# xDeepFM-style recommender: embedding gather, compressed interaction layers, three-layer head

A Trainium2 kernel in raw Bass, and a series of changes to it. Each change is traced through the code, then its result is given.

The batch is handled in 16 blocks of 64 samples: GpSimd gathers embedding rows, TensorE transposes them into `xk` PSUM buffers, and ScalarE copies them to `x0T`. The sync queue writes `x0T` to a DRAM scratch and loads it back as `x0_stack`, `x0_rot` and `spread`. VectorE forms the pairwise products in four rotating `prod` slots, ScalarE rounds split tiles into `hi`, GpSimd or VectorE forms `lo`, and TensorE contracts them into `acc`, from which ScalarE evacuates `xk` and the direct outputs. One step runs layers 1 and 2 of block n and layer 0 of block n + 1, with 47 tiles in `ORDER`; a prologue of seven tiles does layer 0 of block 0. All cross-engine order comes from counting semaphores; `reached` computes the thresholds that count tiles.

## The inputs

The reference program's inputs, by name, type and shape:

~~~text
dense_ctx: float32 [1024, 16]
ids: int32 [1024, 39]
tbl_0: float32 [1250, 16]
tbl_1: float32 [1250, 16]
tbl_2: float32 [12500, 16]
tbl_3: float32 [1000, 16]
tbl_4: float32 [12500, 16]
tbl_5: float32 [1000, 16]
tbl_6: float32 [1000, 16]
tbl_7: float32 [1250, 16]
tbl_8: float32 [1000, 16]
tbl_9: float32 [12500, 16]
tbl_10: float32 [1250, 16]
tbl_11: float32 [1250, 16]
tbl_12: float32 [1000, 16]
tbl_13: float32 [12500, 16]
tbl_14: float32 [1000, 16]
tbl_15: float32 [1000, 16]
tbl_16: float32 [12500, 16]
tbl_17: float32 [1250, 16]
tbl_18: float32 [1000, 16]
tbl_19: float32 [1250, 16]
tbl_20: float32 [12500, 16]
tbl_21: float32 [125000, 16]
tbl_22: float32 [1000, 16]
tbl_23: float32 [12500, 16]
tbl_24: float32 [12500, 16]
tbl_25: float32 [1250, 16]
tbl_26: float32 [12500, 16]
tbl_27: float32 [1250, 16]
tbl_28: float32 [12500, 16]
tbl_29: float32 [125000, 16]
tbl_30: float32 [125000, 16]
tbl_31: float32 [12500, 16]
tbl_32: float32 [125000, 16]
tbl_33: float32 [125000, 16]
tbl_34: float32 [1250, 16]
tbl_35: float32 [12500, 16]
tbl_36: float32 [125000, 16]
tbl_37: float32 [125000, 16]
tbl_38: float32 [12500, 16]
W_top1: float32 [272, 512]
b_top1: float32 [512]
W_top2: float32 [512, 256]
b_top2: float32 [256]
W_top3: float32 [256, 1]
L0_rec_w0: float32 [39, 39, 128]
L0_rec_w1: float32 [39, 64, 128]
L0_rec_w2: float32 [39, 64, 128]
L0_rec_b0: float32 [128]
L0_rec_b1: float32 [128]
L0_rec_b2: float32 [128]
~~~

## The kernel

This version passes the check below.

~~~python
import concourse.bass as bass
from concourse import mybir
from contextlib import ExitStack
BATCH, FIELDS, DIM = 1024, 39, 16
LAYER = 128
NEXT = LAYER // 2
BLOCK = 64
BLOCKS = BATCH // BLOCK
COLS = BLOCK * DIM
BANK = 512
PAIRS = (FIELDS + 1) // 2
SHIFTS = FIELDS // 2 + 1
PER = 3
T0 = -(-SHIFTS // PER)
T1 = -(-FIELDS * NEXT // 128)
ROWS0 = PER * FIELDS
LAST0 = (SHIFTS - PER * (T0 - 1)) * FIELDS
SROWS = FIELDS + SHIFTS - 1
COPIES = 8
STEP = 2 * T1 + T0
QUADS = T1 // 4
TOP1, TOP2 = 512, 256
HALF = DIM // 2
KINDS = ["GFDGFFF", "GFDGF" * 4, "GFDGF" * 4]
TILES = [len(k) for k in KINDS]
SPLITS = [[t for t, k in enumerate(ks) if k != "F"] for ks in KINDS]
FULLS = [[t for t, k in enumerate(ks) if k == "F"] for ks in KINDS]
SPLIT_AT = [0, len(SPLITS[0]), len(SPLITS[0]) + len(SPLITS[1])]
FULL_AT = [0, len(FULLS[0]), len(FULLS[0]) + len(FULLS[1])]
N_SPLIT = sum(map(len, SPLITS))
N_FULL = sum(map(len, FULLS))
PRODS, PARTS = 4, 3
ORDER = [(1, t) for t in range(T1)] + [(0, t) for t in range(T0)] + [(2, t) for t in range(T1)]
L1, L0, L2 = 0, T1, T1 + T0
KIND = [KINDS[l][t] for l, t in ORDER]
def rows(l, t):
    if l == 0:
        return ROWS0 if t < T0 - 1 else LAST0
    return 128 if t < T1 - 1 else FIELDS * NEXT - 128 * (T1 - 1)
PROLOGUE = -1
LAST = BLOCKS - 1
def is_step(n, m):
    return isinstance(n, int) and n == m
def executed(n):
    js = range(L0, L2) if is_step(n, PROLOGUE) else range(STEP)
    return [j for j in js if not (is_step(n, LAST) and L0 <= j < L2)]
def reached(n, j, kinds):
    of_step = sum(k in kinds for k in KIND)
    if is_step(n, PROLOGUE):
        return sum(KIND[i] in kinds for i in range(L0, j + 1))
    prologue = sum(k in kinds for k in KINDS[0])
    if j < 0:
        return n * of_step + prologue - sum(k in kinds for k in KIND[STEP + j + 1:])
    return n * of_step + prologue + sum(KIND[i] in kinds for i in executed(n) if i <= j)
def earlier(n, j):
    return [i for i in reversed(executed(n)) if i < j] + list(range(-1, -STEP - 1, -1))
def product_slot(j):
    return j % PRODS
def product_before(n, j):
    return next(i for i in earlier(n, j) if product_slot(i % STEP) == product_slot(j))
def part_slot(j):
    return sum(k != "F" for k in KIND[:j]) % PARTS
def parts_before(n, j):
    return next(i for i in earlier(n, j) if KIND[i] != "F" and part_slot(i % STEP) == part_slot(j))
def build(nc, ids, base, table, w0, w0t, w1, w2, b0, b1, b2, dense, wt1, bt1, wt2, bt2, wt3, out):
    f32, f32r, i32 = mybir.dt.float32, mybir.dt.float32r, mybir.dt.int32
    ALU = mybir.AluOpType
    ACT = mybir.ActivationFunctionType
    AX = mybir.AxisListType
    scratch = nc.dram_tensor("x0_scratch", [BLOCKS, SROWS, COPIES, COLS], f32, kind="Internal").ap()
    ROW = COPIES * COLS
    with ExitStack() as ctx:
        def sb(name, shape, dt=f32):
            return ctx.enter_context(nc.sbuf_tensor(name, shape, dt))
        def ps(name):
            return ctx.enter_context(nc.psum_tensor(name, [128, COLS], f32))
        def sem(name):
            return ctx.enter_context(nc.semaphore(name))
        rows_idx = sb("rows_idx", [128, BLOCKS * PAIRS], i32)
        base_sb = sb("base_sb", [128, BLOCKS * PAIRS], i32)
        block_idx = [sb(f"block_idx{p}", [128, PAIRS], i32) for p in range(2)]
        emb = [sb(f"emb{p}", [128, PAIRS * DIM]) for p in range(2)]
        ident = sb("ident", [128, 128])
        x0T = sb("x0T", [PAIRS, 2, COLS])
        x0_stack = sb("x0_stack", [ROWS0, COLS])
        x0_rot = sb("x0_rot", [128, T0, COLS])
        spread = sb("spread", [128, T1, COLS])
        prod = sb("prod", [128, PRODS, COLS])
        hi = sb("hi", [128, PARTS, COLS], f32r)
        lo = sb("lo", [128, PARTS, COLS], f32r)
        direct01 = sb("direct01", [128, COLS])
        direct2 = sb("direct2", [128, COLS])
        logit01 = sb("logit01", [128, BLOCK + BATCH])
        logit2 = sb("logit2", [128, BLOCK + BATCH])
        wfull = sb("wfull", [128, N_FULL, LAYER])
        whi = sb("whi", [128, N_SPLIT, LAYER], f32r)
        wlo = sb("wlo", [128, N_SPLIT, LAYER], f32r)
        bias = sb("bias", [LAYER, 3])
        wt3_sb = sb("wt3_sb", [128, TOP2 // 128])
        bt1_sb = sb("bt1_sb", [128, TOP1 // 128])
        bt2_sb = sb("bt2_sb", [128, TOP2 // 128])
        acc = [ps("acc0"), ps("acc1")]
        xk = [ps("xk0"), ps("xk1")]
        STAGED = 5
        stage = spread[:, T1 - STAGED:T1, :].rearrange("p t c -> p (t c)").rearrange("p (w s) -> p w s", s=LAYER)
        w_stage = stage[:, 0:N_SPLIT, :]
        w0f_stage = stage[:, N_SPLIT:N_SPLIT + len(FULLS[0]), :]
        w0t_stage = stage[:, N_SPLIT + len(FULLS[0]):N_SPLIT + len(FULLS[0]) + T0, :]
        wt1_sb = x0_rot[:, 0, :].rearrange("p (t n) -> p t n", n=TOP1)
        wt2_sb = x0_rot[:, 1, :].rearrange("p (t n) -> p t n", n=TOP2)
        dense_sb = x0_rot[0:DIM, 2, 0:BATCH]
        wt1d_sb = x0_rot[0:DIM, 3, 0:TOP1]
        top1 = spread[:, 0:TOP1 // 128, :]
        top2 = spread[:, TOP1 // 128:TOP1 // 128 + TOP2 // 128, :]
        y_sb = spread[0:1, 6, :]
        ids_loaded = sem("ids_loaded")
        idx_added = sem("idx_added")
        idx_ready = sem("idx_ready")
        rows_gathered = [sem(f"rows_gathered{p}") for p in range(2)]
        ident_zero = sem("ident_zero")
        ident_ready = sem("ident_ready")
        half_transposed = sem("half_transposed")
        half_copied = sem("half_copied")
        first_written = sem("first_written")
        replicas_written = sem("replicas_written")
        pairs_loaded = sem("pairs_loaded")
        spread_loaded = [sem(f"spread_loaded{q}") for q in range(QUADS)]
        w0_loaded = sem("w0_loaded")
        w0_cleared = sem("w0_cleared")
        w0_summed = sem("w0_summed")
        w12_loaded = sem("w12_loaded")
        whi_ready = sem("whi_ready")
        wlo_ready = sem("wlo_ready")
        top_loaded = sem("top_loaded")
        bias_loaded = sem("bias_loaded")
        product_ready = sem("product_ready")
        hi_ready = sem("hi_ready")
        lo_ready_d = sem("lo_ready_d")
        lo_ready_g = sem("lo_ready_g")
        tile_used = sem("tile_used")
        z_evacuated = [sem(f"z{l}_evacuated") for l in range(3)]
        direct2_cleared = sem("direct2_cleared")
        direct01_summed = sem("direct01_summed")
        direct2_summed = sem("direct2_summed")
        top1_done = sem("top1_done")
        top1_ready = sem("top1_ready")
        top2_done = sem("top2_done")
        top2_ready = sem("top2_ready")
        y_done = sem("y_done")
        y_ready = sem("y_ready")
        y_stored = sem("y_stored")
        block = ctx.enter_context(nc.Block())
        def each_step(eng, step):
            with eng.Fori(0, BLOCKS // 2 - 1) as g:
                step(2 * g, 0)
                step(2 * g + 1, 1)
            step(LAST - 1, 0)
            step(LAST, 1)
        def past_end(n, ahead):
            return isinstance(n, int) and n + ahead > LAST
        def accumulator(l, parity):
            return acc[1 - parity if l == 0 else parity]
        @block.sync
        def _(sp):
            def load_weights():
                n = len(SPLITS[0])
                sp.dma_start(w_stage[0:ROWS0, 0:n, :], w0[:, 0:n, :]).then_inc(w0_loaded, 16)
                sp.dma_start(w0f_stage[0:ROWS0, 0:len(FULLS[0]) - 1, :], w0[:, n:T0 - 1, :]).then_inc(w0_loaded, 16)
                sp.dma_start(w0f_stage[0:LAST0, len(FULLS[0]) - 1, :], w0[0:LAST0, T0 - 1, :]).then_inc(w0_loaded, 16)
                sp.dma_start(w0t_stage[0:ROWS0, 1:T0 - 1, :], w0t[:, 1:T0 - 1, :]).then_inc(w0_loaded, 16)
                sp.dma_start(w0t_stage[0:LAST0, T0 - 1, :], w0t[0:LAST0, T0 - 1, :]).then_inc(w0_loaded, 16)
                sp.wait_ge(w0_cleared, 1)
                sp.dma_start(w0t_stage[FIELDS:ROWS0, 0, :], w0t[FIELDS:ROWS0, 0, :]).then_inc(w0_loaded, 16)
                for l, b in enumerate((b0, b1, b2)):
                    sp.dma_start(bias[:, l:l + 1], b).then_inc(bias_loaded, 16)
                for l, w in ((1, w1), (2, w2)):
                    n, f = len(SPLITS[l]), len(FULLS[l]) - 1
                    sp.dma_start(w_stage[:, SPLIT_AT[l]:SPLIT_AT[l] + n, :],
                                 w[0:n * 128, :].rearrange("(t p) s -> p t s", p=128)).then_inc(w12_loaded, 16)
                    sp.dma_start(wfull[:, FULL_AT[l]:FULL_AT[l] + f, :],
                                 w[n * 128:(n + f) * 128, :].rearrange("(t p) s -> p t s", p=128)
                                 ).then_inc(w12_loaded, 16)
                    sp.dma_start(wfull[0:rows(l, T1 - 1), FULL_AT[l] + f, :],
                                 w[(n + f) * 128:FIELDS * NEXT, :]).then_inc(w12_loaded, 16)
            def load_top():
                sp.dma_start(wt1_sb[0:NEXT, 0, :], wt1[NEXT:2 * NEXT, :]).then_inc(top_loaded, 16)
                sp.dma_start(wt1_sb[NEXT:128, 0, :], wt1[0:NEXT, :]).then_inc(top_loaded, 16)
                sp.dma_start(wt1_sb[:, 1, :], wt1[128:256, :]).then_inc(top_loaded, 16)
                sp.dma_start(wt1d_sb, wt1[256:256 + DIM, :]).then_inc(top_loaded, 16)
                sp.dma_start(wt2_sb, wt2.rearrange("(t p) n -> p t n", p=128)).then_inc(top_loaded, 16)
                sp.dma_start(wt3_sb[:, :], wt3).then_inc(top_loaded, 16)
                sp.dma_start(bt1_sb[:, :], bt1).then_inc(top_loaded, 16)
                sp.dma_start(bt2_sb[:, :], bt2).then_inc(top_loaded, 16)
                sp.dma_start(dense_sb, dense).then_inc(top_loaded, 16)
            def write_scratch(m):
                sp.wait_ge(half_copied, 2 * m + 2)
                sp.nop(nofuse=True)
                for p in range(2):
                    sp.dma_start(scratch[m, p * PAIRS:(p + 1) * PAIRS, 0, :], x0T[:, p, :]).then_inc(first_written, 16)
                sp.dma_start(scratch[m, FIELDS + 1:SROWS, 0, :],
                             x0T[1:SROWS - FIELDS, 0, :]).then_inc(first_written, 16)
                for p in range(2):
                    sp.dma_start(scratch[m, p * PAIRS:(p + 1) * PAIRS, 1:COPIES, :],
                                 x0T[:, p:p + 1, :].to_broadcast([PAIRS, COPIES - 1, COLS])
                                 ).then_inc(replicas_written, 16)
            def scratch_ap(m, offset, dims):
                return bass.AP(scratch.tensor, m * (SROWS * ROW) + offset, dims)
            def load_pairs(m):
                sp.wait_ge(first_written, 48 * m + 48)
                sp.nop(nofuse=True)
                for r in range(PER):
                    tiles = T0 if PER * (T0 - 1) + r < SHIFTS else T0 - 1
                    sp.dma_start(x0_stack[r * FIELDS:(r + 1) * FIELDS, :],
                                 scratch_ap(m, 0, [[ROW, FIELDS], [1, COLS]])).then_inc(pairs_loaded, 16)
                    sp.dma_start(x0_rot[r * FIELDS:(r + 1) * FIELDS, 0:tiles, :],
                                 scratch_ap(m, r * ROW, [[ROW, FIELDS], [PER * ROW, tiles], [1, COLS]])
                                 ).then_inc(pairs_loaded, 16)
            def load_spread(m, t):
                n = rows(1, t) // (128 // (2 * COPIES))
                sp.dma_start(spread[0:rows(1, t), t, :],
                             scratch_ap(m, 2 * t * ROW, [[COLS, n], [0, 128 // (2 * COPIES)], [1, COLS]])
                             ).then_inc(spread_loaded[t // 4], 16)
            sp.dma_start(rows_idx[:, :], ids).then_inc(ids_loaded, 16)
            sp.dma_start(base_sb[:, :], base).then_inc(ids_loaded, 16)
            load_weights()
            write_scratch(0)
            load_pairs(0)
            sp.wait_ge(replicas_written, 32)
            for t in range(T1):
                if t == T1 - STAGED:
                    sp.wait_ge(wlo_ready, 3)
                load_spread(0, t)
            write_scratch(1)
            sp.wait_ge(product_ready, T0)
            load_pairs(1)
            def step(n, parity):
                if not past_end(n, 2):
                    write_scratch(n + 2)
                    sp.wait_ge(product_ready, reached(n, L0 + T0 - 1, "FDG"))
                    load_pairs(n + 2)
                elif not past_end(n, 1):
                    sp.wait_ge(product_ready, reached(n, L0 + T0 - 1, "FDG"))
                    load_top()
                if not past_end(n, 1):
                    sp.wait_ge(replicas_written, 32 * n + 64)
                    sp.nop(nofuse=True)
                    for t in range(T1):
                        sp.wait_ge(product_ready, reached(n, L2 + t, "FDG"))
                        load_spread(n + 1, t)
            each_step(sp, step)
            sp.wait_ge(y_ready, 2)
            sp.dma_start(out.rearrange("b o -> o b"), y_sb).then_inc(y_stored, 16)
            sp.wait_ge(y_stored, 16)
        @block.gpsimd
        def _(pool):
            def take_indices(m, parity, reuse=True):
                if reuse:
                    pool.wait_ge(rows_gathered[parity], 8 * PAIRS * (m - parity))
                pool.nop(nofuse=True)
                nc.gpsimd.tensor_copy(block_idx[parity][:, :], rows_idx[:, bass.ds(m * PAIRS, PAIRS)]
                                      ).then_inc(idx_ready, 1)
                pool.wait_ge(idx_ready, m + 1)
                if reuse:
                    pool.wait_ge(half_transposed, 2 * m - 2)
                pool.nop(nofuse=True)
            def gather(parity, start, stop):
                for i in range(start, stop):
                    pool.indirect_dma_start(
                        out=emb[parity][:, i * DIM:(i + 1) * DIM], out_offset=None, in_=table,
                        in_offset=bass.IndirectOffsetOnAxis(ap=block_idx[parity][:, i:i + 1], axis=0),
                    ).then_inc(rows_gathered[parity], 16)
            def subtract(n, j):
                r = rows(*ORDER[j])
                pool.wait_ge(hi_ready, reached(n, j, "DG"))
                nc.gpsimd.tensor_tensor(lo[0:r, part_slot(j), :], prod[0:r, product_slot(j), :],
                                        hi[0:r, part_slot(j), :].bitcast(f32), ALU.subtract).then_inc(lo_ready_g, 1)
            nc.gpsimd.memset(ident[:, :], 0.0).then_inc(ident_zero, 1)
            pool.wait_ge(ids_loaded, 32)
            nc.gpsimd.tensor_tensor(rows_idx[:, :], rows_idx[:, :], base_sb[:, :], ALU.add).then_inc(idx_added, 1)
            pool.wait_ge(idx_added, 1)
            take_indices(0, 0, reuse=False)
            gather(0, 0, PAIRS)
            pool.wait_ge(ident_zero, 1)
            nc.gpsimd.affine_select(out=ident[:, :], in_=ident[:, :], compare_op=ALU.not_equal, fill=1.0, base=0,
                                    pattern=[[-1, 128]], channel_multiplier=1).then_inc(ident_ready, 1)
            take_indices(1, 1, reuse=False)
            gather(1, 0, PAIRS // 2)
            at = PAIRS // 2
            for t in range(T0):
                if KINDS[0][t] == "G":
                    subtract(PROLOGUE, L0 + t)
                    gather(1, at, at + 2)
                    at += 2
            gather(1, at, PAIRS)
            take_indices(2, 0)
            def layer(n, at, kinds, m=None, parity=0, start=0, stop=0):
                tiles = [t for t, k in enumerate(kinds) if k == "G"]
                for i, t in enumerate(tiles):
                    subtract(n, at + t)
                    if m is not None:
                        gather(parity, start + i * (stop - start) // len(tiles),
                               start + (i + 1) * (stop - start) // len(tiles))
            layer(0, L1, KINDS[1], 2, 0, 0, PAIRS)
            layer(0, L0, KINDS[0])
            def step(n, parity):
                half = PAIRS // 2
                m = None if past_end(n, 3) else n + 3
                if m is not None:
                    take_indices(m, 1 - parity)
                layer(n, L2, KINDS[2], m, 1 - parity, 0, half)
                if not past_end(n, 1):
                    layer(n + 1, L1, KINDS[1], m, 1 - parity, half, PAIRS)
                if not past_end(n, 2):
                    layer(n + 1, L0, KINDS[0])
            with pool.Fori(0, (BLOCKS - 3) // 2) as g:
                step(2 * g, 0)
                step(2 * g + 1, 1)
            for n in range((BLOCKS - 3) // 2 * 2, BLOCKS):
                step(n, n % 2)
        @block.scalar
        def _(act):
            def copy_half(m, half, source, reuse=True):
                act.wait_ge(half_transposed, 2 * m + half + 1)
                if half == 0 and reuse:
                    act.wait_ge(first_written, 48 * m)
                    act.wait_ge(replicas_written, 32 * m)
                dst = x0T[:, :, half * HALF * BLOCK:(half + 1) * HALF * BLOCK].rearrange("i p (d s) -> i p d s", s=BLOCK)
                src = source[0:PAIRS, :].rearrange("i (d p s) -> i p d s", p=2, s=BLOCK)
                nc.scalar.activation(dst, src, ACT.Copy).then_inc(half_copied, 1)
            def relu(dst, src, l, first, last):
                return nc.scalar.activation(dst, src, ACT.Relu, bias=bias[first:last, l:l + 1])
            def evacuate(l, m, z, done, copied=None, reuse=True):
                if copied is not None:
                    act.wait_ge(half_copied, copied)
                act.wait_ge(tile_used, done)
                if l == 0:
                    relu(xk[0][0:NEXT, :], z[0:NEXT, :], 0, 0, NEXT)
                    relu(xk[0][NEXT:128, :], z[0:NEXT, :], 0, 0, NEXT)
                    if reuse:
                        act.wait_ge(direct01_summed, m)
                    last = relu(direct01[NEXT:128, :], z[NEXT:128, :], 0, NEXT, 128)
                elif l == 1:
                    relu(xk[1][0:NEXT, :], z[NEXT:128, :], 1, NEXT, 128)
                    relu(xk[1][NEXT:128, :], z[NEXT:128, :], 1, NEXT, 128)
                    last = relu(direct01[0:NEXT, :], z[0:NEXT, :], 1, 0, NEXT)
                else:
                    act.wait_ge(direct2_summed, m + 1)
                    last = relu(direct2[:, :], z[:, :], 2, 0, 128)
                last.then_inc(z_evacuated[l], 1)
            def round_hi(n, start, stop):
                for j in range(start, stop):
                    if KIND[j] != "F":
                        r = rows(*ORDER[j])
                        act.wait_ge(product_ready, reached(n, j, "FDG"))
                        if not is_step(n, PROLOGUE):
                            act.wait_ge(tile_used, reached(n, parts_before(n, j), "FDG"))
                        nc.scalar.activation(hi[0:r, part_slot(j), :], prod[0:r, product_slot(j), :],
                                             ACT.Copy).then_inc(hi_ready, 1)
            act.sem_inc(z_evacuated[2], 1)
            for l in range(3):
                act.wait_ge((w0_summed, w12_loaded, w12_loaded)[l], (1, 96, 96)[l])
                n, r = len(SPLITS[l]), rows(l, 0)
                nc.scalar.activation(whi[0:r, SPLIT_AT[l]:SPLIT_AT[l] + n, :],
                                     w_stage[0:r, SPLIT_AT[l]:SPLIT_AT[l] + n, :], ACT.Copy).then_inc(whi_ready, 1)
            act.wait_ge(bias_loaded, 48)
            copy_half(0, 0, xk[0], reuse=False)
            copy_half(0, 1, xk[0])
            round_hi(PROLOGUE, L0, L2)
            evacuate(0, 0, accumulator(0, 1), T0, copied=2, reuse=False)
            copy_half(1, 0, xk[1])
            copy_half(1, 1, xk[1])
            ahead = {l: SPLITS[l][PARTS - 1] + 1 for l in range(3)}
            round_hi(0, L1, L1 + ahead[1])
            def step(n, parity):
                z1, z0, z2 = (accumulator(l, parity) for l in (1, 0, 2))
                round_hi(n, L1 + ahead[1], L0)
                if past_end(n, 1):
                    evacuate(1, n, z1, reached(n, L0 - 1, "FDG"))
                    round_hi(n, L2, STEP)
                    evacuate(2, n, z2, reached(n, STEP - 1, "FDG"))
                    return
                round_hi(n, L0, L2)
                evacuate(1, n, z1, reached(n, L0 - 1, "FDG"), copied=4)
                if not past_end(n, 2):
                    copy_half(n + 2, 0, xk[0])
                round_hi(n, L2, L2 + ahead[2])
                if not past_end(n, 2):
                    copy_half(n + 2, 1, xk[0])
                evacuate(0, n + 1, z0, reached(n, L2 - 1, "FDG"), copied=None if past_end(n, 2) else 2 * n + 6)
                round_hi(n, L2 + ahead[2], STEP)
                round_hi(n + 1, L1, L1 + ahead[1])
                evacuate(2, n, z2, reached(n, STEP - 1, "FDG"))
            each_step(act, step)
            act.wait_ge(top_loaded, 9 * 16)
            halves = BATCH // BANK
            for c in range(halves):
                cols = slice(c * BANK, (c + 1) * BANK)
                for m in range(TOP1 // 128):
                    act.wait_ge(top1_done, c * (TOP1 // 128) + m + 1)
                    nc.scalar.activation(top1[:, m, cols], (acc + xk)[m][:, cols], ACT.Relu,
                                         bias=bt1_sb[:, m:m + 1]).then_inc(top1_ready, 1)
            for c in range(halves):
                cols = slice(c * BANK, (c + 1) * BANK)
                for m in range(TOP2 // 128):
                    act.wait_ge(top2_done, c * (TOP2 // 128) + m + 1)
                    nc.scalar.activation(top2[:, m, cols], acc[m][:, cols], ACT.Relu,
                                         bias=bt2_sb[:, m:m + 1]).then_inc(top2_ready, 1)
            for c in range(halves):
                cols = slice(c * BANK, (c + 1) * BANK)
                act.wait_ge(y_done, c + 1)
                nc.scalar.activation(y_sb[:, cols], xk[0][0:1, cols], ACT.Copy).then_inc(y_ready, 1)
        @block.vector
        def _(dve):
            nc.vector.memset(w0t_stage[:, 0, :], 0.0).then_inc(w0_cleared, 1)
            nc.vector.memset(direct2[:, :], 0.0).then_inc(direct2_cleared, 1)
            dve.wait_ge(direct2_cleared, 1)
            dve.wait_ge(w0_loaded, 6 * 16)
            n, f = len(SPLITS[0]), len(FULLS[0])
            nc.vector.tensor_tensor(wfull[0:ROWS0, 0:f - 1, :], w0f_stage[0:ROWS0, 0:f - 1, :],
                                    w0t_stage[0:ROWS0, n:T0 - 1, :], ALU.add)
            nc.vector.tensor_tensor(wfull[0:LAST0, f - 1, :], w0f_stage[0:LAST0, f - 1, :],
                                    w0t_stage[0:LAST0, T0 - 1, :], ALU.add)
            nc.vector.tensor_tensor(w_stage[0:ROWS0, 0:n, :], w_stage[0:ROWS0, 0:n, :],
                                    w0t_stage[0:ROWS0, 0:n, :], ALU.add).then_inc(w0_summed, 1)
            dve.wait_ge(w0_summed, 1)
            for l in range(3):
                dve.wait_ge(whi_ready, l + 1)
                part = slice(SPLIT_AT[l], SPLIT_AT[l] + len(SPLITS[l]))
                r = rows(l, 0)
                nc.vector.tensor_tensor(wlo[0:r, part, :], w_stage[0:r, part, :], whi[0:r, part, :].bitcast(f32),
                                        ALU.subtract).then_inc(wlo_ready, 1)
            def product(n, j):
                l, t = ORDER[j]
                r = rows(l, t)
                if not is_step(n, PROLOGUE) or j - L0 >= PRODS:
                    i = product_before(n, j)
                    if KIND[i] == "F":
                        dve.wait_ge(tile_used, reached(n, i, "FDG"))
                    elif KIND[i] == "D":
                        dve.wait_ge(lo_ready_d, reached(n, i, "D"))
                    else:
                        dve.wait_ge(lo_ready_g, reached(n, i, "G"))
                in0, in1 = (x0_stack[0:r, :], x0_rot[0:r, t, :]) if l == 0 else (spread[0:r, t, :], xk[l - 1][0:r, :])
                nc.vector.tensor_tensor(prod[0:r, product_slot(j), :], in0, in1, ALU.mult).then_inc(product_ready, 1)
            def subtract(n, j):
                r = rows(*ORDER[j])
                dve.wait_ge(hi_ready, reached(n, j, "DG"))
                nc.vector.tensor_tensor(lo[0:r, part_slot(j), :], prod[0:r, product_slot(j), :],
                                        hi[0:r, part_slot(j), :].bitcast(f32), ALU.subtract).then_inc(lo_ready_d, 1)
            DELAY = 2
            def tiles(n, start, stop):
                for j in range(start, stop):
                    l, t = ORDER[j]
                    if l == 0 and t == 0:
                        dve.wait_ge(pairs_loaded, 2 * PER * 16 * (n + 2))
                    if l > 0 and t == 0:
                        dve.wait_ge(z_evacuated[l - 1], n + 1)
                    if l == 1 and t % 4 == 0:
                        dve.wait_ge(spread_loaded[t // 4], 64 * n + 64)
                    product(n, j)
                    if j - DELAY >= start and KIND[j - DELAY] == "D":
                        subtract(n, j - DELAY)
                    if l == 1 and t == T1 // 2:
                        sum_direct2(n)
                    if l == 2 and t == 1:
                        sum_direct01(n)
                for j in range(stop - DELAY, stop):
                    if KIND[j] == "D":
                        subtract(n, j)
            def sum_over_d(dst, src, column):
                return nc.vector.tensor_reduce(dst[:, bass.ds(column, BLOCK)],
                                               src[:, :].rearrange("p (d s) -> p s d", d=DIM), AX.X, ALU.add)
            def sum_direct01(m):
                sum_over_d(logit01, direct01, BLOCK * m + BLOCK).then_inc(direct01_summed, 1)
            def sum_direct2(n):
                dve.wait_ge(z_evacuated[2], n + 1)
                sum_over_d(logit2, direct2, BLOCK * n).then_inc(direct2_summed, 1)
            tiles(PROLOGUE, L0, L2)
            def step(n, parity):
                if past_end(n, 1):
                    tiles(n, L1, L0)
                    tiles(n, L2, STEP)
                else:
                    tiles(n, L1, STEP)
            each_step(dve, step)
            sum_direct2(BLOCKS)
        @block.tensor
        def _(pe):
            def transpose_half(m, parity, half, target, reuse=True):
                if half == 0:
                    pe.wait_ge(rows_gathered[parity], 8 * PAIRS * (m + 2 - parity))
                if reuse:
                    pe.wait_ge(half_copied, 2 * m + half)
                by_dim = emb[parity][:, :].rearrange("p (i d) -> p d i", d=DIM)
                for i in range(HALF):
                    last = nc.tensor.transpose(target[0:PAIRS, i * 128:(i + 1) * 128],
                                               by_dim[:, half * HALF + i, :], ident[:, :])
                last.then_inc(half_transposed, 1)
            def contract(n, start, stop, z):
                for j in range(start, stop):
                    l, t = ORDER[j]
                    r = rows(l, t)
                    first, last = j == start, j == stop - 1
                    cols = [slice(c * BANK, (c + 1) * BANK) for c in range(COLS // BANK)]
                    if KIND[j] == "F":
                        w = FULL_AT[l] + FULLS[l].index(t)
                        pe.wait_ge(product_ready, reached(n, j, "FDG"))
                        for c in cols:
                            mm = nc.tensor.matmul(z[:, c], wfull[0:r, w, :], prod[0:r, product_slot(j), c],
                                                  start=first, stop=last)
                    else:
                        w = SPLIT_AT[l] + SPLITS[l].index(t)
                        slot = part_slot(j)
                        pe.wait_ge(hi_ready, reached(n, j, "DG"))
                        for c in cols:
                            nc.tensor.matmul(z[:, c], whi[0:r, w, :], hi[0:r, slot, c], start=first, stop=False)
                            nc.tensor.matmul(z[:, c], wlo[0:r, w, :], hi[0:r, slot, c], start=False, stop=False)
                        if KIND[j] == "D":
                            pe.wait_ge(lo_ready_d, reached(n, j, "D"))
                        else:
                            pe.wait_ge(lo_ready_g, reached(n, j, "G"))
                        for c in cols:
                            mm = nc.tensor.matmul(z[:, c], whi[0:r, w, :], lo[0:r, slot, c], start=False, stop=last)
                    mm.then_inc(tile_used, 1)
            pe.wait_ge(ident_ready, 1)
            transpose_half(0, 0, 0, xk[0], reuse=False)
            transpose_half(0, 0, 1, xk[0])
            pe.wait_ge(wlo_ready, 1)
            contract(PROLOGUE, L0, L2, accumulator(0, 1))
            transpose_half(1, 1, 0, xk[1])
            transpose_half(1, 1, 1, xk[1])
            pe.wait_ge(wlo_ready, 3)
            def step(n, parity):
                pe.wait_ge(z_evacuated[0], n + 1)
                contract(n, L1, L0, accumulator(1, parity))
                if not past_end(n, 2):
                    transpose_half(n + 2, parity, 0, xk[0])
                if not past_end(n, 1):
                    pe.wait_ge(z_evacuated[2], n + 1)
                    contract(n, L0, L2, accumulator(0, parity))
                if not past_end(n, 2):
                    transpose_half(n + 2, parity, 1, xk[0])
                pe.wait_ge(z_evacuated[1], n + 1)
                contract(n, L2, STEP, accumulator(2, parity))
            each_step(pe, step)
            pe.wait_ge(top_loaded, 9 * 16)
            halves = [slice(c * BANK, (c + 1) * BANK) for c in range(BATCH // BANK)]
            pe.wait_ge(z_evacuated[2], BLOCKS + 1)
            pe.wait_ge(direct01_summed, BLOCKS)
            for c, cols in enumerate(halves):
                if c == len(halves) - 1:
                    pe.wait_ge(direct2_summed, BLOCKS + 1)
                samples = slice(BLOCK + c * BANK, BLOCK + (c + 1) * BANK)
                for m in range(TOP1 // 128):
                    ms = slice(m * 128, (m + 1) * 128)
                    z = (acc + xk)[m][:, cols]
                    nc.tensor.matmul(z, wt1_sb[:, 0, ms], logit01[:, samples], start=True, stop=False)
                    nc.tensor.matmul(z, wt1_sb[:, 1, ms], logit2[:, samples], start=False, stop=False)
                    nc.tensor.matmul(z, wt1d_sb[:, ms], dense_sb[:, cols], start=False,
                                     stop=True).then_inc(top1_done, 1)
            for c, cols in enumerate(halves):
                for m in range(TOP2 // 128):
                    for k in range(TOP1 // 128):
                        pe.wait_ge(top1_ready, c * (TOP1 // 128) + max(k, m) + 1)
                        last = nc.tensor.matmul(acc[m][:, cols], wt2_sb[:, k, m * 128:(m + 1) * 128],
                                                top1[:, k, cols], start=(k == 0), stop=(k == TOP1 // 128 - 1))
                    last.then_inc(top2_done, 1)
            for c, cols in enumerate(halves):
                for k in range(TOP2 // 128):
                    pe.wait_ge(top2_ready, c * (TOP2 // 128) + k + 1)
                    last = nc.tensor.matmul(xk[0][0:1, cols], wt3_sb[:, k:k + 1], top2[:, k, cols],
                                            start=(k == 0), stop=(k == TOP2 // 128 - 1))
                last.then_inc(y_done, 1)
def kernel(**inputs):
    import numpy as np
    import concourse.bacc as bacc
    from concourse import mybir as mb
    from concourse.bass_utils import run_bass_kernel_spmd
    def a(name):
        return np.asarray(inputs[name])
    field = (np.arange(2)[:, None] * PAIRS + np.arange(PAIRS)[None, :]) % FIELDS
    ids = a("ids").reshape(BLOCKS, BLOCK, FIELDS)[:, :, field]
    ids = ids.transpose(2, 1, 0, 3).reshape(128, BLOCKS * PAIRS)
    start = np.cumsum([0] + [a(f"tbl_{f}").shape[0] for f in range(FIELDS - 1)]).astype(np.int32)
    base = np.broadcast_to(start[field][:, None, None, :], (2, BLOCK, BLOCKS, PAIRS)).reshape(128, BLOCKS * PAIRS)
    row = np.arange(ROWS0)[:, None]
    h = row % FIELDS
    k = (h + PER * np.array(SPLITS[0] + FULLS[0])[None, :] + row // FIELDS) % FIELDS
    w0 = a("L0_rec_w0")
    def by_tile(w, l):
        w = w.reshape(FIELDS * NEXT, LAYER)
        return np.concatenate([w[t * 128:(t + 1) * 128] for t in SPLITS[l] + FULLS[l]])
    w1 = a("L0_rec_w1")
    b1 = a("L0_rec_b1")
    arrays = {
        "ids": ids,
        "base": base,
        "table": np.concatenate([a(f"tbl_{f}") for f in range(FIELDS)]),
        "w0": w0[h, k],
        "w0t": w0[k, h],
        "w1": by_tile(np.concatenate([w1[:, :, NEXT:], w1[:, :, :NEXT]], axis=2), 1),
        "w2": by_tile(a("L0_rec_w2"), 2),
        "b0": a("L0_rec_b0").reshape(LAYER, 1),
        "b1": np.concatenate([b1[NEXT:], b1[:NEXT]]).reshape(LAYER, 1),
        "b2": a("L0_rec_b2").reshape(LAYER, 1),
        "dense": a("dense_ctx").T,
        "wt1": a("W_top1"),
        "bt1": a("b_top1").reshape(TOP1 // 128, 128).T,
        "wt2": a("W_top2"),
        "bt2": a("b_top2").reshape(TOP2 // 128, 128).T,
        "wt3": a("W_top3").reshape(TOP2 // 128, 128).T,
    }
    arrays = {n: np.ascontiguousarray(v) for n, v in arrays.items()}
    nc = bacc.Bacc("TRN2", target_bir_lowering=False, num_devices=1, dynamic_dma_scratch_size=4096)
    aps = [nc.dram_tensor(n, v.shape, mb.dt.from_np(v.dtype), kind="ExternalInput").ap() for n, v in arrays.items()]
    out = nc.dram_tensor("out", (BATCH, 1), mb.dt.float32, kind="ExternalOutput").ap()
    build(nc, *aps, out)
    r = run_bass_kernel_spmd(nc, [arrays], core_ids=[0])
    return r.results[0]["out"]
~~~

## The check

Each version is built for the chip and then run in the instruction-level simulator with its race detector on. The run must end, and the outputs must be finite and agree with the reference within bounds. A version can fail by a data race (a PSUM bank conflict among them), a semaphore race, a deadlock, NaN or inf, wrong values, a read of memory that it has not written, or a refusal by the build. The simulator fills memory that was never written with NaN and refuses most reads of bytes that still belong to an earlier tile.

## Change 1, to the kernel above

~~~diff
--- before.py
+++ after.py
@@ -366,7 +366,7 @@
             copy_half(0, 0, xk[0], reuse=False)
             copy_half(0, 1, xk[0])
             round_hi(PROLOGUE, L0, L2)
-            evacuate(0, 0, accumulator(0, 1), T0, copied=2, reuse=False)
+            evacuate(0, 0, accumulator(0, 1), T0, reuse=False)
             copy_half(1, 0, xk[1])
             copy_half(1, 1, xk[1])
             ahead = {l: SPLITS[l][PARTS - 1] + 1 for l in range(3)}
~~~

The change drops the `half_copied` wait from the prologue's `evacuate(0, 0, ...)` on the scalar queue and leaves its `tile_used` wait at `T0`. Two things are to be checked: whether `tile_used` can reach `T0` only after `half_copied` has reached 2, and whether the `relu` writes into `xk[0]` are ordered after the reads of `xk[0]` by `copy_half(0, 0)` and `copy_half(0, 1)`.

`tile_used` rises once per tile through `mm.then_inc(tile_used, 1)`, so `T0` = 7 needs all seven prologue tiles contracted. Their first product stands behind `dve.wait_ge(pairs_loaded, 2 * PER * 16 * (n + 2))`, which is 96 at n = -1. The six loads of `load_pairs(0)` supply those 6 × 16. They stand behind `sp.wait_ge(first_written, 48 * m + 48)`, and the three DMAs that supply 48 stand behind `sp.wait_ge(half_copied, 2 * m + 2)`, which is 2. The first place holds: no tile is contracted while `half_copied` is below 2.

`half_copied` is raised by the copy activations themselves, so it counts completed copies. `copy_half(1, 0, xk[1])` stands after the evacuation on the strictly FIFO scalar queue and cannot contribute yet. The value 2 therefore means that `copy_half(0, 0, xk[0], reuse=False)` and `copy_half(0, 1, xk[0])` have both finished reading `xk[0]`.

Both `relu` writes into `xk[0]` follow `act.wait_ge(tile_used, done)`, the end of this chain, so they come after both reads.

Verdict: it passes the check.

Result: the version passed the check.

## Change 2, on top of change 1

~~~diff
--- before.py
+++ after.py
@@ -194,7 +194,6 @@
                 sp.dma_start(dense_sb, dense).then_inc(top_loaded, 16)
             def write_scratch(m):
                 sp.wait_ge(half_copied, 2 * m + 2)
-                sp.nop(nofuse=True)
                 for p in range(2):
                     sp.dma_start(scratch[m, p * PAIRS:(p + 1) * PAIRS, 0, :], x0T[:, p, :]).then_inc(first_written, 16)
                 sp.dma_start(scratch[m, FIELDS + 1:SROWS, 0, :],
@@ -207,7 +206,6 @@
                 return bass.AP(scratch.tensor, m * (SROWS * ROW) + offset, dims)
             def load_pairs(m):
                 sp.wait_ge(first_written, 48 * m + 48)
-                sp.nop(nofuse=True)
                 for r in range(PER):
                     tiles = T0 if PER * (T0 - 1) + r < SHIFTS else T0 - 1
                     sp.dma_start(x0_stack[r * FIELDS:(r + 1) * FIELDS, :],
@@ -243,7 +241,6 @@
                     load_top()
                 if not past_end(n, 1):
                     sp.wait_ge(replicas_written, 32 * n + 64)
-                    sp.nop(nofuse=True)
                     for t in range(T1):
                         sp.wait_ge(product_ready, reached(n, L2 + t, "FDG"))
                         load_spread(n + 1, t)
@@ -329,9 +326,7 @@
                 nc.scalar.activation(dst, src, ACT.Copy).then_inc(half_copied, 1)
             def relu(dst, src, l, first, last):
                 return nc.scalar.activation(dst, src, ACT.Relu, bias=bias[first:last, l:l + 1])
-            def evacuate(l, m, z, done, copied=None, reuse=True):
-                if copied is not None:
-                    act.wait_ge(half_copied, copied)
+            def evacuate(l, m, z, done, reuse=True):
                 act.wait_ge(tile_used, done)
                 if l == 0:
                     relu(xk[0][0:NEXT, :], z[0:NEXT, :], 0, 0, NEXT)
@@ -380,13 +375,13 @@
                     evacuate(2, n, z2, reached(n, STEP - 1, "FDG"))
                     return
                 round_hi(n, L0, L2)
-                evacuate(1, n, z1, reached(n, L0 - 1, "FDG"), copied=4)
+                evacuate(1, n, z1, reached(n, L0 - 1, "FDG"))
                 if not past_end(n, 2):
                     copy_half(n + 2, 0, xk[0])
                 round_hi(n, L2, L2 + ahead[2])
                 if not past_end(n, 2):
                     copy_half(n + 2, 1, xk[0])
-                evacuate(0, n + 1, z0, reached(n, L2 - 1, "FDG"), copied=None if past_end(n, 2) else 2 * n + 6)
+                evacuate(0, n + 1, z0, reached(n, L2 - 1, "FDG"))
                 round_hi(n, L2 + ahead[2], STEP)
                 round_hi(n + 1, L1, L1 + ahead[1])
                 evacuate(2, n, z2, reached(n, STEP - 1, "FDG"))
~~~

The change removes three `sp.nop(nofuse=True)` calls on the sync queue and the `copied` parameter of `evacuate` with its `half_copied` wait. Two things are to be checked: whether each wait in `write_scratch`, `load_pairs` and `step` still holds every DMA after it, and whether `evacuate(0, n + 1, ...)` writes `xk[0]` only after `copy_half(n + 2, 1, xk[0])` is known to have read it.

On the sync queue the thresholds stay: `half_copied` at 2m + 2, `first_written` at 48m + 48 for three DMAs per block, `replicas_written` at 32n + 64 for two per block through block n + 1. The Trainium skill, page "DMA: Bandwidth & Descriptors", says a semaphore wait happens on the issuing sequencer before dispatch. SP therefore dispatches nothing behind a wait until it passes, and a nop adds no signal. The first place holds.

In step n, TensorE issues `contract(n, L0, L2, accumulator(0, parity))` and only then `transpose_half(n + 2, parity, 1, xk[0])`. On ScalarE, `copy_half(n + 2, 1, xk[0])` waits for that transpose and reads `xk[0]` on 20 partitions. The next instruction, `relu(xk[0][0:NEXT, :], ...)`, waits only for `tile_used` at 47n + 34. Matmuls complete in program order, so that count is already full when the copy starts to read.

The copy's only completion signal is `half_copied`, which the evacuation no longer awaits. Queue order starts the write after the copy but does not finish the read. From step 0 on, the write to `xk[0]` races with it.

Verdict: it fails with a data race.

Result: the version failed with a data race.

~~~text
RaceCondition: Single-core race (core 0)
WRITE(xk0) without proper synchronization with prior op READ(xk0) which is Activation instruction #36, but this WRITE is only synchronized with Activation instructions through #32.
Prior Instruction I-1505 : ACT Activation wait:S[half_transposed]>=R[Activation_tmp_1502] out=[dt.float32@x0T_set+512:[[2048, 20], [1024, 2], [1, 512]]] in=[dt.float32@xk0_set:[[1024, 20], [64, 2], [128, 8], [1, 64]], 0, 1, 0] func=ActivationFunctionType.Copy  update:S[half_copied]++1
Current Instruction I-1509 : ACT Activation wait:S[tile_used]>=R[Activation_tmp_1506] out=[dt.float32@xk0_set:[[1024, 64], [1, 1024]]] in=[dt.float32@acc1_set:[[1024, 64], [1, 1024]], dt.float32@bias_set:[[3, 64], [1, 1]], 1, 0] func=ActivationFunctionType.Relu 
~~~

## Change 3, to the kernel above

~~~diff
--- before.py
+++ after.py
@@ -300,7 +300,8 @@
                     if m is not None:
                         gather(parity, start + i * (stop - start) // len(tiles),
                                start + (i + 1) * (stop - start) // len(tiles))
-            layer(0, L1, KINDS[1], 2, 0, 0, PAIRS)
+            layer(PROLOGUE, L0, KINDS[0], 2, 0, 0, 4)
+            layer(0, L1, KINDS[1], 2, 0, 4, PAIRS)
             layer(0, L0, KINDS[0])
             def step(n, parity):
                 half = PAIRS // 2
~~~

The change adds a `layer(PROLOGUE, L0, KINDS[0], ...)` call on the gpsimd queue and moves the first four gathers of block 2 into it. Two things are to be checked: whether the gathers fill each column of `emb[0]` once and give `rows_gathered[0]` its expected count, and whether `lo_ready_g` is incremented once per G tile, as `reached(n, j, "G")` counts.

`KINDS[0]` has G tiles at positions 0 and 3, so the added call issues `gather` for columns 0–1 and 2–3. The eight G tiles of `KINDS[1]` then take columns 4 to 19, two each. All 20 columns are filled once, and 20 × 16 = 320 joins block 0's 320 to give the 640 that `transpose_half` awaits at m = 2. The gathers hold.

The same call also runs `subtract(PROLOGUE, 20)` and `subtract(PROLOGUE, 23)`, which the loop over `range(T0)` has already run. `lo_ready_g` would get four prologue increments where `reached` counts two, letting later waits pass two tiles early.

Before that count misleads a waiter, the repeat of tile 20 reads `prod` slot 20 % 4 = 0, waiting only for `hi_ready` at 1, long since true. Product 24 writes slot 0 too. `product_before` gives it tile 20, so VectorE proceeds once `lo_ready_g` is 1, which the first subtract supplied. The furthest VectorE progress GpSimd has awaited is `hi_ready` at 3, covering products 20 to 23. Nothing orders the repeated read against product 24's write: a data race on `prod`.

Verdict: it fails with a data race.

Result: the version failed with a data race.

~~~text
RaceCondition: Single-core race (core 0)
READ(prod) without proper synchronization with prior op WRITE(prod) which is DVE instruction #13, but this READ is only synchronized with DVE instructions through #12.
Prior Instruction I-2012 : DVE TensorTensor wait:S[lo_ready_g]>=1 out=[dt.float32@prod_set:[[4096, 117], [1, 1024]]] in=[dt.float32@x0_stack_set:[[1024, 117], [1, 1024]], dt.float32@x0_rot_set+4096:[[7168, 117], [1, 1024]]] op=AluOpType.mult  update:S[product_ready]++1
Current Instruction I-774 :  PL TensorTensor wait:S[hi_ready]>=1 out=[dt.float32r@lo_set:[[3072, 117], [1, 1024]]] in=[dt.float32@prod_set:[[4096, 117], [1, 1024]], dt.float32@hi_set:[[3072, 117], [1, 1024]]] op=AluOpType.subtract  update:S[lo_ready_g]++1
~~~

## Change 4, on top of change 1

~~~diff
--- before.py
+++ after.py
@@ -194,7 +194,6 @@
                 sp.dma_start(dense_sb, dense).then_inc(top_loaded, 16)
             def write_scratch(m):
                 sp.wait_ge(half_copied, 2 * m + 2)
-                sp.nop(nofuse=True)
                 for p in range(2):
                     sp.dma_start(scratch[m, p * PAIRS:(p + 1) * PAIRS, 0, :], x0T[:, p, :]).then_inc(first_written, 16)
                 sp.dma_start(scratch[m, FIELDS + 1:SROWS, 0, :],
@@ -207,7 +206,6 @@
                 return bass.AP(scratch.tensor, m * (SROWS * ROW) + offset, dims)
             def load_pairs(m):
                 sp.wait_ge(first_written, 48 * m + 48)
-                sp.nop(nofuse=True)
                 for r in range(PER):
                     tiles = T0 if PER * (T0 - 1) + r < SHIFTS else T0 - 1
                     sp.dma_start(x0_stack[r * FIELDS:(r + 1) * FIELDS, :],
@@ -243,7 +241,6 @@
                     load_top()
                 if not past_end(n, 1):
                     sp.wait_ge(replicas_written, 32 * n + 64)
-                    sp.nop(nofuse=True)
                     for t in range(T1):
                         sp.wait_ge(product_ready, reached(n, L2 + t, "FDG"))
                         load_spread(n + 1, t)
@@ -386,7 +383,7 @@
                 round_hi(n, L2, L2 + ahead[2])
                 if not past_end(n, 2):
                     copy_half(n + 2, 1, xk[0])
-                evacuate(0, n + 1, z0, reached(n, L2 - 1, "FDG"), copied=None if past_end(n, 2) else 2 * n + 6)
+                evacuate(0, n + 1, z0, reached(n, L2 - 1, "FDG"))
                 round_hi(n, L2 + ahead[2], STEP)
                 round_hi(n + 1, L1, L1 + ahead[1])
                 evacuate(2, n, z2, reached(n, STEP - 1, "FDG"))
~~~

The change removes three `sp.nop(nofuse=True)` calls on the sync queue and the `copied` argument of `evacuate(0, n + 1, ...)` in the scalar `step`. Two things are to be checked: whether the `relu` writes into `xk[0]` are ordered after the read by `copy_half(n + 2, 1, xk[0])`, and whether the `half_copied`, `first_written` and `replicas_written` waits still hold all DMAs that follow them.

In step n the TensorE queue holds `contract(n, L0, L2, accumulator(0, parity))` ahead of `transpose_half(n + 2, parity, 1, xk[0])`. `copy_half(n + 2, 1, xk[0])` waits for `half_transposed` at 2n + 6, which that transpose supplies, and then reads `xk[0]`. The evacuation behind it waits for `tile_used` at `reached(n, L2 - 1, "FDG")` = 47n + 34, a count completed by matmuls ahead of the transpose. The wait is satisfied before the copy begins and says nothing about its end.

The Trainium skill, page "ScalarE: Activation LUTs", states that back-to-back ACTIVATEs overlap, so queue position does not close the read either. `relu(xk[0][0:NEXT, :], z[0:NEXT, :], 0, 0, NEXT)` writes partitions 0–63, and the copy reads 0–19. The first place breaks.

The sync waits keep their values: 2m + 2, 48m + 48 and 32n + 64. Each is served on the SP sequencer before it dispatches the next DMA, so every later DMA of that stream is held, and a nop carries no signal. That place holds, but `xk[0]` is overwritten in a data race from step 0.

Verdict: it fails with a data race.

Result: the version failed with a data race.

~~~text
RaceCondition: Single-core race (core 0)
WRITE(xk0) without proper synchronization with prior op READ(xk0) which is Activation instruction #36, but this WRITE is only synchronized with Activation instructions through #32.
Prior Instruction I-1506 : ACT Activation wait:S[half_transposed]>=R[Activation_tmp_1503] out=[dt.float32@x0T_set+512:[[2048, 20], [1024, 2], [1, 512]]] in=[dt.float32@xk0_set:[[1024, 20], [64, 2], [128, 8], [1, 64]], 0, 1, 0] func=ActivationFunctionType.Copy  update:S[half_copied]++1
Current Instruction I-1510 : ACT Activation wait:S[tile_used]>=R[Activation_tmp_1507] out=[dt.float32@xk0_set:[[1024, 64], [1, 1024]]] in=[dt.float32@acc1_set:[[1024, 64], [1, 1024]], dt.float32@bias_set:[[3, 64], [1, 1]], 1, 0] func=ActivationFunctionType.Relu 
~~~

## Change 5, to the kernel above

~~~diff
--- before.py
+++ after.py
@@ -386,7 +386,7 @@
                 round_hi(n, L2, L2 + ahead[2])
                 if not past_end(n, 2):
                     copy_half(n + 2, 1, xk[0])
-                evacuate(0, n + 1, z0, reached(n, L2 - 1, "FDG"), copied=None if past_end(n, 2) else 2 * n + 6)
+                evacuate(0, n + 1, z0, reached(n, L2 - 1, "FDG"))
                 round_hi(n, L2 + ahead[2], STEP)
                 round_hi(n + 1, L1, L1 + ahead[1])
                 evacuate(2, n, z2, reached(n, STEP - 1, "FDG"))
~~~

The change drops the `half_copied` wait from `evacuate(0, n + 1, ...)` in the scalar `step` and leaves its `tile_used` wait. Two things are to be checked: whether the layer 1 products of step `n` have finished reading `xk[0]` before the `relu` writes it, and whether those writes are ordered after the read of `xk[0]` by `copy_half(n + 2, 1, xk[0])`.

Layer 1 products take `xk[l - 1]`, here `xk[0]`, at j = 0 to 19. The evacuation waits for `tile_used` at `reached(n, L2 - 1, "FDG")` = 7 + 47n + 27. TensorE raises it per tile in program order, and each tile's matmuls wait for `product_ready`, or for `hi_ready`, which itself follows `product_ready`. At that count products 0 to 19 of step n have been written, so their reads of `xk[0]` are over. The first place holds.

`copy_half(n + 2, 1, xk[0])` is the last reader ahead of the evacuation on ScalarE. It waits for `half_transposed` at 2n + 6, supplied by `transpose_half(n + 2, parity, 1, xk[0])`, which TensorE issues after the tiles up to L2 - 1. Thus `tile_used` reaches its threshold before this copy may start, and the wait cannot show that the copy ended.

The copy reports its end only through `half_copied`, and no wait between it and `relu(xk[0][0:NEXT, :], ...)` depends on that increment. Consecutive activations overlap, so FIFO issue does not complete the read. The write to partitions 0–63 races with the copy's read of partitions 0–19, first in step 0.

Verdict: it fails with a data race.

Result: the version failed with a data race.

~~~text
RaceCondition: Single-core race (core 0)
WRITE(xk0) without proper synchronization with prior op READ(xk0) which is Activation instruction #36, but this WRITE is only synchronized with Activation instructions through #32.
Prior Instruction I-1518 : ACT Activation wait:S[half_transposed]>=R[Activation_tmp_1515] out=[dt.float32@x0T_set+512:[[2048, 20], [1024, 2], [1, 512]]] in=[dt.float32@xk0_set:[[1024, 20], [64, 2], [128, 8], [1, 64]], 0, 1, 0] func=ActivationFunctionType.Copy  update:S[half_copied]++1
Current Instruction I-1522 : ACT Activation wait:S[tile_used]>=R[Activation_tmp_1519] out=[dt.float32@xk0_set:[[1024, 64], [1, 1024]]] in=[dt.float32@acc1_set:[[1024, 64], [1, 1024]], dt.float32@bias_set:[[3, 64], [1, 1]], 1, 0] func=ActivationFunctionType.Relu 
~~~
